# A change to a kernel

A Trainium2 kernel in raw Bass. Each change is traced through the code before it is run; then its result is given, and at the end why.

## The inputs

From the reference program:

~~~python
kernel_name = 'mk_adaln_d1_jaxref_r8_c2e7fd'
_drawn_inputs = setup_inputs
def setup_inputs(seed: int=0):
    np.random.seed(seed)
    _w = jnp.asarray
    def _L0_attn_setup():
        import jax, jax.numpy as jnp
        import numpy as np
        B, L, C = (2, 512, 128)
        H, WIN = (16, 128)
        D = C // H
        key = jax.random.key(seed)
        ks = jax.random.split(key, 9)
        s = 0.02
        return {'x': jax.random.normal(ks[0], (B, L, C), jnp.float32), 'wq': jax.random.normal(ks[1], (C, C), jnp.float32) * s, 'bq': jnp.zeros((C,), jnp.float32), 'wk': jax.random.normal(ks[2], (C, C), jnp.float32) * s, 'bk': jnp.zeros((C,), jnp.float32), 'wv': jax.random.normal(ks[3], (C, C), jnp.float32) * s, 'bv': jnp.zeros((C,), jnp.float32), 'wo': jax.random.normal(ks[4], (C, C), jnp.float32) * s, 'bo': jnp.zeros((C,), jnp.float32)}
    _L0_attn_in = _L0_attn_setup()
    def _L0_ffn_setup():
        import jax, jax.numpy as jnp
        import numpy as np
        W_SCALE = 0.02
        TOP_K = 2
        key = jax.random.key(seed)
        ks = jax.random.split(key, 5)
        B, S, H, I, E = (2, 128, 128, 512, 8)
        return {'x': jax.random.normal(ks[0], (B, S, H), dtype=jnp.float32), 'gate': jax.random.normal(ks[1], (H, E), dtype=jnp.float32) * W_SCALE, 'experts_w1': jax.random.normal(ks[2], (E, H, I), dtype=jnp.float32) * W_SCALE, 'experts_w2': jax.random.normal(ks[3], (E, I, H), dtype=jnp.float32) * W_SCALE, 'experts_w3': jax.random.normal(ks[4], (E, H, I), dtype=jnp.float32) * W_SCALE}
    _L0_ffn_in = _L0_ffn_setup()
    _L0_c = _w((lambda *s: np.random.randn(*s).astype(np.float32) * 0.05)(8, 128))
    _L0_wmod = _w((lambda *s: np.random.randn(*s).astype(np.float32) * 0.05)(128, 6 * 128) * 128 ** (-0.5))
    _d = {'L0_attn_x': _L0_attn_in['x'], 'L0_attn_wq': _L0_attn_in['wq'], 'L0_attn_bq': _L0_attn_in['bq'], 'L0_attn_wk': _L0_attn_in['wk'], 'L0_attn_bk': _L0_attn_in['bk'], 'L0_attn_wv': _L0_attn_in['wv'], 'L0_attn_bv': _L0_attn_in['bv'], 'L0_attn_wo': _L0_attn_in['wo'], 'L0_attn_bo': _L0_attn_in['bo'], 'L0_ffn_gate': _L0_ffn_in['gate'], 'L0_ffn_experts_w1': _L0_ffn_in['experts_w1'], 'L0_ffn_experts_w2': _L0_ffn_in['experts_w2'], 'L0_ffn_experts_w3': _L0_ffn_in['experts_w3'], 'L0_c': _L0_c, 'L0_wmod': _L0_wmod}
    _x0 = _d['L0_attn_x']
    _d['L0_attn_x'] = jax.random.normal(jax.random.fold_in(jax.random.key(seed), 1), (8, 256, 128), dtype=_x0.dtype)
    del _x0
    return _d
def setup_inputs(seed=0):
    import zlib
    import numpy as np
    out = dict(_drawn_inputs(seed))
    spreads = {'L0_attn_bq': (0.0, 0.8),
     'L0_attn_bk': (0.0, 0.8),
     'L0_attn_bv': (0.0, 0.8),
     'L0_attn_bo': (0.0, 0.323)}
    factors = {'L0_attn_wq': 8.0,
     'L0_attn_wk': 8.0,
     'L0_attn_wv': 8.0,
     'L0_attn_wo': 8.0,
     'L0_ffn_gate': 8.0,
     'L0_ffn_experts_w1': 8.0,
     'L0_ffn_experts_w2': 8.0,
     'L0_ffn_experts_w3': 8.0}
    for name, (base, spread) in spreads.items():
        noise = np.random.default_rng([zlib.crc32(name.encode()), seed]).standard_normal(out[name].shape)
        drawn = base * np.exp(spread * noise) if base else spread * noise
        out[name] = jnp.asarray(drawn.astype(out[name].dtype))
    for name, factor in factors.items():
        out[name] = (out[name] * factor).astype(out[name].dtype)
    return out
~~~

## The kernel

This version passes the check below. Parts that the changes do not touch are left out, as marked.

~~~python
from contextlib import ExitStack
import numpy as np
import concourse.bass as bass
from concourse import mybir
P = 128
ALU = mybir.AluOpType
ACT = mybir.ActivationFunctionType
AX = mybir.AxisListType
F32 = mybir.dt.float32
BF16 = mybir.dt.bfloat16
I32 = mybir.dt.int32
U32 = mybir.dt.uint32
# ... lines 13 to 30 left out
def adaln_attention_moe(nc, x, wq, bq, wk, bk, wv, bv, wo, bo, gate, w1, w2, w3, c, wmod, out):
    B, L, C = x.shape
    NT = B * L // P
    E, _, I = w1.shape
    NC = I // P
    NTOK = B * L
    TOPK = 2
    NTILE = (TOPK * NTOK - E) // P + E
    TRING = 3
    XRING = 5
    PAYRING = 3
# ... lines 42 to 45 left out
    NEARLY = -(-(TOPK * L * EB - E * (P - 1)) // P)
# ... lines 47 to 52 left out
    with ExitStack() as ctx:
# ... lines 54 to 59 left out
        y_d = nc.dram_tensor("y_d", [TOPK * NTOK + (E + NDUMMY) * P, C], F32, kind="Internal").ap()
# ... lines 61 to 65 left out
        ones_b = sb("ones_b", [P, P], BF16)
        iota_e = sb("iota_e", [P, E])
        iota_a = sb("iota_a", [P, NTILE])
        row_ids = sb("row_ids", [P, TOPK, NT], I32)
        blank = sb("blank", [P, E + NDUMMY, W])
        iotas = sb("iotas", [P, 64], I32)
        topf = sb("topf", [P, NT, TOPK])
        pick = sb("pick", [P, TOPK, NT, E], BF16)
        used = sb("used", [P, NT, E], BF16)
        before = sb("before", [P, NT + 1, E], BF16)
        dest = sb("dest", [P, B, TOPK, 2], I32)
        picked = sb("picked", [P, 2, TOPK, 2, E])
# ... lines 78 to 139 left out
        pay = sb("pay", [P, PAYRING, TOPK, 2, W])
# ... lines 141 to 143 left out
        topi = sb("topi", [P, NT, 8], U32)
        start = probs[:].rearrange("p k a h q -> p (k a h q)")
        wmod_sb = start[:, 0:6 * C]
        wraw = start[:, 6 * C:8 * C].rearrange("p (w c) -> p w c", c=C)
        used_moe = {"kd": 0, "qs": 0}
        moe_space = {"kd": kd[:].rearrange("p r h q t -> p (r h q t)").bitcast(F32), "qs": qs[:].rearrange("p r q t -> p (r q t)").bitcast(F32)}
        def moe_buf(where, ring, n):
            lo = used_moe[where]
            used_moe[where] += ring * n
            return moe_space[where][:, lo:lo + ring * n].rearrange("p (r c) -> p r c", c=n)
        w1_t = moe_buf("kd", TRING, I)
        w3_t = moe_buf("kd", TRING, I)
        w2_t = moe_buf("kd", TRING, I)
        gate_act = moe_buf("kd", TRING, I)
        hid = moe_buf("qs", TRING, I)
        xsT = moe_buf("qs", TRING, P)
        xs = moe_buf("qs", XRING, W)
        assert NC * P == I and all(used_moe[k] <= moe_space[k].shape[1] for k in used_moe)
        ybuf = probs[:].rearrange("p k a h q -> p (k a h q)")
        y01 = ybuf[:, 0:TOPK * NT * C].rearrange("p (k t c) -> p k t c", k=TOPK, c=C)
        comb = ybuf[:, TOPK * NT * C:(TOPK + 1) * NT * C].rearrange("p (t c) -> p t c", c=C)
        outb = ybuf[:, (TOPK + 1) * NT * C:(TOPK + 2) * NT * C].rearrange("p (t c) -> p t c", c=C)
        psA = ctx.enter_context(nc.psum_tensor("psA", [P, 2, 2, 512], F32))
        psB = ctx.enter_context(nc.psum_tensor("psB", [P, 2, 512], F32))
        psO = ctx.enter_context(nc.psum_tensor("psO", [P, 2, L], F32))
        psM = ctx.enter_context(nc.psum_tensor("psM", [P, 512], F32))
        psG, psU = (psA[:, 0, 0, :], psA[:, 1, 0, :]), (psA[:, 0, 1, :], psA[:, 1, 1, :])
        psX, psY = psB[:, 0, 0:P], psB[:, 1, 0:C]
        def stack_words(r):
            return kd[:, r].rearrange("p h q t -> p h (q t)").bitcast(F32)
# ... lines 174 to 182 stand in the diff
        h2_copied = [sem(f"h2_copied{r}") for r in range(PAYRING)]
        scattered = [sem(f"scattered{r}") for r in range(YRING)]
        s = {n: sem(n) for n in (
            "moe_w route_const iota_steps picks_ready rank_ps count_ps rank_read dest_ready list_steps list_ready wt_steps wt_exp mixed tail_steps blank_ready blanked "
            "xsT_first xsT_ps xsT_ready g_ps u_ps silu_ready hid_ready w1_ready w3_ready y_ps y_ready "
            "out_stored "
            "x_in0 x_in1 x_in2 c_in wmod_in0 wmod_in1 w_in wv_in wo_in consts masks zero_ready pair_ready cT_ps e_c silu_c silu_steps modT_ps modrow_ps modT_ok mod_steps mod_stored wqk_ok "
            "ln1_steps veps_ok rstd_ok stack_const0 stack_const1 vx_zero vx_ones "
            "xn_ready xnT_ps hT_ready qk_ps qkf_ready part_cast part1_cast resid_ready part2_ready v_ps v_ready "
            "scoresA rowmax half_max mT_ps mT_ready emin_ready m_in0 m_in1 "
            "scoresB exped masked pv o_ready oT_ps pad_ready den_steps normed aT_ps aT_ready op_ps t1_ready xg_ready x1_ready "
            "ln2_steps rs2_ready xn2_ready h2m_ready h2_ready h2T_ps h2T_ready lg_ps lg_ready top_ready"
        ).split()}
        y_in = [sem(f"y_in{i}") for i in range(len(ENDS) - 1)]
        out_ready = [sem(f"out_ready{i}") for i in range(len(ENDS) - 1)]
        mod_in = [sem(f"mod_in{b}") for b in range(B)]
        stack_in = [sem(f"stack_in{i}") for i in range(RING)]
        block = ctx.enter_context(nc.Block())
        y_t = y_d[0:TOPK * NTOK].rearrange("(k p t) c -> p k t c", k=TOPK, p=P)
        result_down = lambda n: (scattered[n % YRING], 16 * (n // YRING + 1))
        tok = lambda ap: ap.rearrange("b (t p) c -> p (b t) c", p=P)
        xs_put_by = lambda b: [(xs_put[r], 16 * 2 * TOPK * len(range(r, b, PAYRING))) for r in range(PAYRING)]
        NMOVES = (1 + H2) * NSLOT
        @block.sync
        def _(sp):
            def load_x(i, lo, hi):
                sp.dma_start(x_sb[:, lo:hi, :], tok(x)[:, lo:hi, :]).then_inc(s[f"x_in{i}"], 16)
            load_x(0, 0, 2)
            sp.dma_start(wraw[:, 0, :], wq).then_inc(s["w_in"], 16)
            sp.dma_start(wraw[:, 1, :], wk).then_inc(s["w_in"], 16)
# ... lines 213 to 247 left out
                sp.wait_ge(s["mod_steps"], 7)
                sp.dma_start(mod_d, modrow[:, 0:5, :].rearrange("b r c -> b (r c)")).then_inc(s["mod_stored"], 16)
            def broadcast_mod_rows(b):
                sp.wait_ge(s["mod_stored"], 16)
                sp.dma_start(mod_sb[:, b].rearrange("p r c -> p (r c)"), mod_d[b].partition_broadcast(P)).then_inc(mod_in[b], 16)
            def fill_blanks():
                sp.wait_ge(s["blank_ready"], 2)
                sp.dma_start(xs_d[E * CAP:XROWS].rearrange("(n p) w -> p n w", p=P), blank[:, E:]).then_inc(s["blanked"], 16)
                sp.dma_start(xs_d[0:E * CAP].rearrange("(e r) w -> r e w", r=CAP)[0:P], blank[:, 0:E]).then_inc(s["blanked"], 16)
            def copy_h2(b):
                sp.wait_ge(s["h2_ready"], b + 1)
                sp.dma_start(pay[:, b % PAYRING, 1, :, 0:C], pay[:, b % PAYRING, 0, :, 0:C]).then_inc(h2_copied[b % PAYRING], 16)
            def load_w2(n):
                if n >= TRING:
                    sp.wait_ge(s["y_ps"], n - TRING + 1)
                e = sp.value_load(tile_e[0:1, bass.ds(n, 1)], min_val=0, max_val=E - 1)
                sp.dma_start(w2_t[:, n % TRING].rearrange("p (k c) -> p k c", c=C),
                             w2[bass.ds(e, 1)].rearrange("e (k p) c -> p (e k) c", p=P)).then_inc(w2_in[n % TRING], 16)
            def load_xs(n):
                if n >= XRING:
                    sp.wait_ge(*result_down(n - XRING))
                row = sp.value_load(tile_row[0:1, bass.ds(n, 1)], min_val=0, max_val=XROWS - P)
                sp.dma_start(xs[:, n % XRING], xs_d[bass.ds(row, P), :]).then_inc(xs_in[n % XRING], 16)
            for step in range(-AHEAD, B + 1):
                if step == 0:
                    store_mod_rows()
                if RING <= step + AHEAD - 1 < B:
                    move_parts(step + AHEAD - 1)
                if 0 <= step + AHEAD < RING:
                    move_parts(step + AHEAD)
                if 2 <= step < 2 + E // 2:
# ... lines 279 to 285 stand in the diff
            sp.wait_ge(s["list_ready"], 2)
            sp.wait_ge(s["scoresB"], 2 * NPAIR * B)
            for n in range(TRING):
                load_w2(n)
            for done, count in xs_put_by(EB):
                sp.wait_ge(done, count)
            for n in range(XRING):
                load_xs(n)
            copy_h2(B - 2)
            for n in range(NTILE):
                if n + TRING < NTILE:
                    if n + TRING == NEARLY:
                        sp.wait_ge(s["list_ready"], 4)
                    load_w2(n + TRING)
                if n + XRING < NTILE:
                    if n + XRING == NEARLY:
                        sp.wait_ge(s["list_ready"], 4)
                        sp.wait_ge(s["blanked"], 32)
                        for done, count in xs_put_by(B):
                            sp.wait_ge(done, count)
                    load_xs(n + XRING)
                if n == 2:
                    copy_h2(B - 1)
            for n in range(NTILE - YRING, NTILE):
                sp.wait_ge(*result_down(n))
            for i, (lo, hi) in enumerate(zip(ENDS, ENDS[1:])):
                sp.dma_start(y01[:, 0, lo:hi], y_t[:, 0, lo:hi]).then_inc(y_in[i], 16)
            for i, (lo, hi) in enumerate(zip(ENDS, ENDS[1:])):
                sp.wait_ge(out_ready[i], 1)
                sp.dma_start(tok(out)[:, lo:hi], outb[:, lo:hi]).then_inc(s["out_stored"], 16)
            sp.wait_ge(s["out_stored"], 16 * len(out_ready))
        @block.scalar
        def _(act):
# ... lines 319 to 324 left out
            def fill_vx(r):
                v = vx[:, r].rearrange("p k q h c -> p (k q h c)")
                nc.scalar.copy(v, zero_f[:].broadcast_to([P, v.shape[1]])).then_inc(s["vx_zero"], 1)
            act.wait_ge(s["pair_ready"], 1)
            nc.scalar.copy(stack_words(0), one_pair[:].rearrange("p (h o) -> p h o", o=1).broadcast_to([P, H2, NPAIR * L // 2])).then_inc(s["stack_const0"], 1)
# ... lines 330 to 393 left out
            def aT_copy(b):
# ... lines 395 to 397 left out
                nc.scalar.copy(aT[:], late(b)[:, 0:L]).then_inc(s["aT_ready"], 1)
            def h2T_copy(b):
# ... lines 400 to 402 left out
                nc.scalar.copy(h2T[:], late(b)[:, 0:L]).then_inc(s["h2T_ready"], 1)
            def weights_exp(b):
                tt = slice(2 * b, 2 * b + 2)
                act.wait_ge(s["wt_steps"], b + 1)
                nc.scalar.activation(wts[:, 1, tt], wts[:, 0, tt], ACT.Exp).then_inc(s["wt_exp"], 1)
# ... lines 408 to 489 left out
        def _(pool):
# ... lines 491 to 546 left out
            def x1_sum(b):
                pool.wait_ge(s["t1_ready"], 2 * b + 2)
# ... lines 549 to 560 left out
            def h2_shift(b):
                r = b % PAYRING
                if b >= PAYRING:
                    pool.wait_ge(xs_put[r], 16 * 2 * TOPK * (b // PAYRING))
# ... lines 565 to 569 left out
            def put_rows(b, k, t):
                r = b % PAYRING
                pool.wait_ge(s["dest_ready"], 3 * b + 3)
                if k == 1:
                    pool.wait_ge(h2_copied[r], 16 * (b // PAYRING + 1))
                pool.indirect_dma_start(xs_d, bass.IndirectOffsetOnAxis(ap=dest[:, b, k, t:t + 1], axis=0),
                                        pay[:, r, k, t], None).then_inc(xs_put[r], 16)
            def weights_pow(b):
                tt = slice(2 * b, 2 * b + 2)
                pool.wait_ge(s["wt_steps"], b + 1)
                nc.gpsimd.tensor_tensor(wts[:, 1, tt], euler[:], wts[:, 0, tt], ALU.pow).then_inc(s["wt_exp"], 1)
            v = iotas[:]
            nc.gpsimd.iota(v[:, 0:E], [[1, E]], base=0, channel_multiplier=0).then_inc(s["iota_steps"], 1)
            nc.gpsimd.iota(v[:, E:E + NTILE], [[1, NTILE]], base=0, channel_multiplier=0).then_inc(s["iota_steps"], 1)
            nc.gpsimd.iota(row_ids[:], [[NTOK, TOPK], [1, NT]], base=0, channel_multiplier=NT).then_inc(s["iota_steps"], 1)
            pool.wait_ge(s["iota_steps"], 3)
            nc.gpsimd.tensor_copy(iota_e[:], v[:, 0:E]).then_inc(s["route_const"], 1)
            nc.gpsimd.tensor_copy(iota_a[:], v[:, E:E + NTILE]).then_inc(s["route_const"], 1)
            nc.gpsimd.memset(ones_b[:], 1.0).then_inc(s["route_const"], 1)
            nc.gpsimd.memset(upto[:], 0.0).then_inc(s["route_const"], 1)
            nc.gpsimd.memset(taken[:], 0.0).then_inc(s["route_const"], 1)
            nc.gpsimd.memset(euler[:], float(np.e)).then_inc(s["route_const"], 1)
            nc.gpsimd.memset(blank[:], 0.0).then_inc(s["blank_ready"], 1)
            pool.wait_ge(s["blank_ready"], 1)
            nc.gpsimd.iota(blank[:, :, C:C + 1].rearrange("p n o -> p (n o)").bitcast(I32), [[P, E + NDUMMY]], base=TOPK * NTOK,
                           channel_multiplier=1).then_inc(s["blank_ready"], 1)
            pool.wait_ge(s["route_const"], 6)
            nc.gpsimd.affine_select(out=tri[:], in_=ones_b[:], compare_op=ALU.is_gt, fill=0.0, base=0,
                                    pattern=[[1, P]], channel_multiplier=-1).then_inc(s["route_const"], 1)
            nc.gpsimd.tensor_scalar(before[:, 0, :], iota_e[:], float(CAP // P), 1.0, ALU.mult, ALU.add).then_inc(s["route_const"], 1)
            nc.gpsimd.tensor_scalar(part_tile[:, 0], iota_e[0:1], -float(CAP // P), 0.5 / P - 1.5, ALU.mult, ALU.add).then_inc(s["route_const"], 1)
            nc.gpsimd.tensor_scalar(part_tile[:, 1], iota_e[0:1], -float(CAP // P), -0.5 - 0.5 / P, ALU.mult, ALU.add).then_inc(s["route_const"], 1)
            for step in range(-AHEAD, B + 1):
                has = lambda b: 0 <= b < B
# ... lines 604 to 611 stand in the diff
                        x1_sum(step - 3)
                    if j % 2 == 1 and has(step - 1):
                        mask_probs(step - 1, j - 1)
                    if j == 2 and step > -AHEAD and has(step + AHEAD + 1):
                        ln1_rstd(step + AHEAD + 1)
                    if j == 4 and has(step - 3) and step - 3 < B - 1:
                        h2_scale(step - 3)
                    if j == 5 and has(step - 3) and step - 3 < B - 1:
                        h2_shift(step - 3)
                    if j == 4 and has(step - 2):
                        pad_term(step - 2)
                    if j == 7 and step > 1 - AHEAD and has(step + AHEAD):
                        part2(step + AHEAD)
                    if j == 6 and has(step - 1):
                        b = step - 1
                        pool.wait_ge(mod_in[b], 16)
                        pool.wait_ge(s["xn_ready"], b + 1)
                        xg(b)
            def scatter(n):
                if n == NEARLY:
                    for m in range(NEARLY - YRING, NEARLY):
                        pool.wait_ge(*result_down(m))
# ... lines 634 to 647 stand in the diff
                if n == 1:
                    weights_pow(B - 3)
                if n == 2:
                    ln2_rstd(B - 1)
                if n == 3:
                    put_rows(B - 3, 0, 0)
                if n == 4:
                    weights_pow(B - 2)
                    put_rows(B - 3, 0, 1)
                if n == 5:
                    weights_pow(B - 1)
                    put_rows(B - 3, 1, 1)
                if n == 6:
                    put_rows(B - 2, 0, 1)
                if n == 7:
                    put_rows(B - 2, 1, 1)
                if n == 8:
                    put_rows(B - 1, 0, 1)
                if n == 9:
                    put_rows(B - 1, 1, 1)
                scatter(n)
                if n == 4:
                    put_rows(B - 3, 1, 0)
                if n == 5:
                    put_rows(B - 2, 0, 0)
                if n == 6:
                    put_rows(B - 2, 1, 0)
                if n == 7:
                    put_rows(B - 1, 0, 0)
                if n == 8:
                    put_rows(B - 1, 1, 0)
        @block.vector
        def _(dve):
# ... lines 681 to 719 left out
            for r in range(1, RING):
                nc.vector.tensor_copy(stack_words(r), one_pair[:].rearrange("p (h o) -> p h o", o=1).broadcast_to([P, H2, NPAIR * L // 2])).then_inc(s["stack_const1"], 1)
# ... lines 722 to 774 left out
            def normalise_attn(b):
                dve.wait_ge(s["pad_ready"], b + 1)
                dve.wait_ge(s["oT_ps"], b + 1)
                ps = late(b)[:, 0:2 * L].rearrange("p (q r) -> p q r", r=VCOL)
# ... lines 779 to 785 left out
                nc.vector.tensor_tensor(
                    attn[:].rearrange("p t (q h d) -> p (t q) h d", h=H2, d=D),
                    ps[:, :, 0:16].rearrange("p q (h d) -> p q h d", d=D),
                    den[:, 2].rearrange("p t (q h o) -> p (t q) h o", h=H2, o=1).broadcast_to([P, 2 * NPAIR, H2, D]),
                    ALU.mult).then_inc(s["normed"], 1)
            def gate_attn(b):
# ... lines 792 to 795 left out
                nc.vector.tensor_tensor(t1[:], late(b)[:, 0:2 * C].rearrange("p (t c) -> p t c", c=C),
                                        mod_sb[:, b, 0:1, :].broadcast_to([P, 2, C]), ALU.mult).then_inc(s["t1_ready"], 2)
            def x1_last(b):
                dve.wait_ge(s["t1_ready"], 2 * b + 2)
# ... lines 800 to 802 left out
            def h2_last(b):
                dve.wait_ge(s["xn2_ready"], 2 * b + 2)
                dve.wait_ge(s["h2_ready"], b)
                nc.vector.tensor_tensor(h2m[:], xn2[:], mod_sb[:, b, 2:3, :].broadcast_to([P, 2, C]), ALU.mult).then_inc(s["h2m_ready"], 2)
                dve.wait_ge(s["h2m_ready"], 2 * b + 2)
                dve.wait_ge(xs_put[b % PAYRING], 16 * 2 * TOPK * (b // PAYRING))
                dve.wait_ge(s["h2T_ps"], b - PAYRING + 1)
                nc.vector.tensor_tensor(pay[:, b % PAYRING, 0, :, 0:C], h2m[:], mod_sb[:, b, 1:2, :].broadcast_to([P, 2, C]), ALU.add).then_inc(s["h2_ready"], 1)
# ... lines 811 to 816 left out
                for t in range(2):
                    last = nc.vector.bn_aggr(mv2[:, t, :], stats2[:, t, :])
                last.then_inc(s["ln2_steps"], 1)
                dve.wait_ge(s["ln2_steps"], 3 * b + 2)
                if b >= 1:
                    dve.wait_ge(s["rs2_ready"], b)
                nc.vector.tensor_scalar(ve2[:], mv2[:, :, 1], EPS, None, ALU.add).then_inc(s["ln2_steps"], 1)
            def ln2_normalise(b):
                dve.wait_ge(s["rs2_ready"], b + 1)
                if b >= 1:
                    dve.wait_ge(s["h2m_ready"], 2 * b)
                for t in range(2):
                    nc.vector.tensor_scalar(xn2[:, t], x_sb[:, 2 * b + t, :], mv2[:, t, 0:1], rs2[:, t:t + 1],
                                            ALU.subtract, ALU.mult).then_inc(s["xn2_ready"], 1)
            def logits_copy(b):
                dve.wait_ge(s["lg_ps"], b + 1)
                nc.vector.tensor_copy(lg[:, 2 * b:2 * b + 2, :],
                                      late(b)[:, 0:16].rearrange("p (t e) -> p t e", e=8)).then_inc(s["lg_ready"], 1)
            def top2(b):
                dve.wait_ge(s["lg_ready"], b + 1)
                for t in range(2 * b, 2 * b + 2):
                    last = nc.vector.max(top[:, t, :], lg[:, t, :])
                    last.then_inc(s["top_ready"], 1)
                dve.wait_ge(s["top_ready"], 4 * b + 2)
                for t in range(2 * b, 2 * b + 2):
                    nc.vector.max_index(topi[:, t, :], top[:, t, :], lg[:, t, :]).then_inc(s["top_ready"], 1)
                tt = slice(2 * b, 2 * b + 2)
                nc.vector.tensor_tensor(wts[:, 0, tt], top[:, tt, 1], top[:, tt, 0], ALU.subtract).then_inc(s["wt_steps"], 1)
                dve.wait_ge(s["top_ready"], 4 * b + 4)
                nc.vector.tensor_copy(topf[:, tt], topi[:, tt, 0:TOPK]).then_inc(s["picks_ready"], 1)
# ... lines 847 to 855 stand in the diff
                for i in range(2):
                    nc.vector.tensor_tensor(before[:, 2 * b + i + 1], before[:, 2 * b + i], used[:, 2 * b + i],
                                            ALU.add).then_inc(s["picks_ready"], 1)
                    dve.wait_ge(s["picks_ready"], 6 * b + 5 + i)
            def mix(b):
                tt, r = slice(2 * b, 2 * b + 2), b % PAYRING
                dve.wait_ge(s["wt_exp"], b + 1)
                nc.vector.tensor_scalar(wts[:, 2, tt], wts[:, 1, tt], 1.0, None, ALU.add).then_inc(s["mixed"], 1)
                dve.wait_ge(s["mixed"], 2 * b + 1)
                nc.vector.reciprocal(pay[:, r, 0, :, C + 1], wts[:, 2, tt]).then_inc(s["mixed"], 1)
                dve.wait_ge(s["mixed"], 2 * b + 2)
                nc.vector.tensor_tensor(pay[:, r, 1, :, C + 1], wts[:, 1, tt], pay[:, r, 0, :, C + 1], ALU.mult).then_inc(s["dest_ready"], 1)
            def place_rows(b):
                dve.wait_ge(s["rank_ps"], b + 1)
                if b >= 2:
                    dve.wait_ge(s["dest_ready"], 3 * b - 3)
                nc.vector.tensor_tensor(
                    picked[:, b % 2], pick[:, :, 2 * b:2 * b + 2],
                    rank_at(b).rearrange("p (o t e) -> p o t e", o=1, e=E).broadcast_to([P, TOPK, 2, E]), ALU.mult).then_inc(s["rank_read"], 1)
                nc.vector.tensor_copy(pay[:, b % PAYRING, :, :, C:C + 1].rearrange("p k t o -> p k (t o)").bitcast(I32),
                                      row_ids[:, :, 2 * b:2 * b + 2]).then_inc(s["dest_ready"], 1)
                mix(b)
                dve.wait_ge(s["rank_read"], b + 1)
                nc.vector.tensor_reduce(dest[:, b], picked[:, b % 2], AX.X, ALU.max).then_inc(s["dest_ready"], 1)
            list_count = [0]
            def list_done(ins):
                list_count[0] += 1
                ins.then_inc(s["list_steps"], 1)
                dve.wait_ge(s["list_steps"], list_count[0])
            def up_to(i, rows):
# ... lines 886 to 895 left out
            def tile_list(lo, n, to_next):
                at = slice(lo, lo + n)
                list_done(nc.vector.tensor_tensor(
                    passed[:, 0:n], upto[:, 3:4, E:].broadcast_to([1, n, E]),
                    iota_a[0:1, 0:n].rearrange("p (a o) -> p a o", o=1).broadcast_to([1, n, E]), ALU.is_le))
                nc.vector.tensor_reduce(list_sum[:, 0, 0:n], passed[:, 0:n], AX.X, ALU.add).then_inc(s["list_steps"], 1)
                list_count[0] += 1
                list_done(nc.vector.tensor_tensor(skipped[:, 0:n], passed[:, 0:n], to_next.rearrange("p (o e) -> p o e", o=1).broadcast_to([1, n, E]), ALU.mult))
                nc.vector.tensor_scalar(tile_e[:, at], list_sum[:, 0, 0:n], float(E - 1), None, ALU.min).then_inc(s["list_ready"], 1)
                list_done(nc.vector.tensor_reduce(list_sum[:, 1, 0:n], skipped[:, 0:n], AX.X, ALU.add))
                if lo == 0:
                    nc.vector.scalar_tensor_tensor(out=tile_row[:, at], in0=iota_a[0:1, 1:n + 1], scalar=float(P), in1=list_sum[:, 1, 0:n],
                                                   op0=ALU.mult, op1=ALU.add).then_inc(s["list_ready"], 1)
                else:
                    list_done(nc.vector.scalar_tensor_tensor(out=list_sum[:, 2, 0:n], in0=iota_a[0:1, 0:n], scalar=float(P), in1=list_sum[:, 1, 0:n],
                                                             op0=ALU.mult, op1=ALU.add))
                    nc.vector.scalar_tensor_tensor(out=tile_row[:, at], in0=tile_base[:, 0:1].broadcast_to([1, n]), scalar=1.0, in1=list_sum[:, 2, 0:n],
                                                   op0=ALU.mult, op1=ALU.add).then_inc(s["list_ready"], 1)
            def early_list():
                dve.wait_ge(s["count_ps"], 1)
                up_to(0, count_at(EB - 1))
                list_done(nc.vector.tensor_scalar(jump[:], upto[:, 0, E:], -float(P), float(CAP), ALU.mult, ALU.add))
                tile_list(0, NEARLY, jump[:])
                list_done(nc.vector.tensor_scalar(taken[:, 0, E:], upto[:, 3, E:], float(NEARLY), None, ALU.min))
                list_done(nc.vector.tensor_tensor(taken[:, 1, 0:E], taken[:, 0, E:], taken[:, 0, E - 1:2 * E - 1], ALU.subtract))
            def late_list():
                up_to(1, count_at(B - 1))
                list_done(nc.vector.scalar_tensor_tensor(out=tile_base[:, 0:E], in0=upto[:, 3, E:], scalar=-float(P), in1=count_at(B - 1),
                                                         op0=ALU.mult, op1=ALU.add))
                list_done(nc.vector.tensor_scalar(tile_base[:, E:], upto[:, 3, 2 * E - 1:], -float(P), float(E * CAP), ALU.mult, ALU.add))
                list_done(nc.vector.tensor_tensor(tile_jump[:], tile_base[:, 1:], tile_base[:, 0:E], ALU.subtract))
                tile_list(NEARLY, NLATE, tile_jump[:])
            for step in range(-AHEAD, B + 1):
                if step == -1:
# ... lines 930 to 939 stand in the diff
                        logits_copy(step - 4)
                        top2(step - 4)
                    if j == 3 and has(step - 3):
                        ln2_stats(step - 3)
                    if j == 4 and step == -AHEAD:
                        residual(0)
                        part2_first(0)
                        ln1_stats(1)
                    if j == 4 and has(step + AHEAD):
                        values(step + AHEAD)
                    if j == 6 and has(step - 2):
                        normalise_attn(step - 2)
                    if has(step):
# ... lines 953 to 962 stand in the diff
                        early_list()
                    if j == 1 and step > -AHEAD and has(step + AHEAD + 1):
                        ln1_stats(step + AHEAD + 1)
                    if j == 3 and has(step):
                        half_max(step, 0)
                    if j == 4 and has(step - 3):
                        ln2_normalise(step - 3)
                    if j == 4 and step - 3 == B - 1:
                        h2_last(step - 3)
                    if j == 5 and step > -AHEAD and has(step + AHEAD):
                        residual(step + AHEAD)
                    if j == 7 and step == 1 - AHEAD:
                        part2_first(1)
                    if j == 7 and has(step + AHEAD + 1):
                        normalise(step + AHEAD + 1)
            tail_count = [0]
            def step_done(ins):
                tail_count[0] += 1
                ins.then_inc(s["tail_steps"], 1)
                dve.wait_ge(s["tail_steps"], tail_count[0])
            def gate_hidden(m, r):
                dve.wait_ge(s["silu_ready"], m + 1)
                dve.wait_ge(s["u_ps"], m + 1)
                nc.vector.tensor_tensor(hid[:, r], psU[m % 2], gate_act[:, r], ALU.mult).then_inc(s["hid_ready"], 1)
            def expert(n):
                return dve.value_load(tile_e[0:1, bass.ds(n, 1)], min_val=0, max_val=E - 1)
            def w1_copy(n, r):
                if n >= TRING:
                    dve.wait_ge(s["g_ps"], n - TRING + 1)
                e = expert(n)
# ... lines 993 to 1004 left out
            for n in range(NTILE):
# ... lines 1006 to 1014 left out
                if n == 2:
                    place_rows(B - 3)
# ... lines 1017 to 1021 left out
                if n == 4:
                    logits_copy(B - 1)
                    top2(B - 1)
                    place_rows(B - 2)
                if n == 5:
                    place_rows(B - 1)
                    late_list()
            for i, (lo, hi) in enumerate(zip(ENDS, ENDS[1:])):
                tt = slice(lo, hi)
                dve.wait_ge(y_in[i], 32)
                step_done(nc.vector.tensor_tensor(comb[:, tt], y01[:, 0, tt], y01[:, 1, tt], ALU.add))
                v = comb[:, tt].rearrange("p (b t) c -> p b t c", t=2)
                step_done(nc.vector.tensor_tensor(v, v, mod_sb[:, lo // 2:hi // 2, 3:4, :].broadcast_to([P, (hi - lo) // 2, 2, C]), ALU.mult))
                nc.vector.tensor_tensor(outb[:, tt], comb[:, tt], x_sb[:, tt], ALU.add).then_inc(out_ready[i], 1)
        @block.tensor
        def _(pe):
# ... lines 1038 to 1043 left out
            def take_late(b, *release):
                if b < B - 1:
                    take_psM(*release)
                else:
                    for name, value in last_late[0]:
                        pe.wait_ge(s[name], value)
                    last_late[0] = release
# ... lines 1051 to 1114 left out
                    last = nc.tensor.matmul(psB[:, kt, h * L:(h + 1) * L], kd[0:SROWS + H2, r, h, j, kt * P:(kt + 1) * P],
                                            qs[0:SROWS + H2, r, j, :], start=True, stop=True)
                last.then_inc(s["scoresB"], 1)
            def weigh_values(b, i):
                half, piece = i // 4, i % 4
                h, kt = piece // 2, piece % 2
                if piece == 0:
                    pe.wait_ge(s["masked"], 8 * b + 4 * half + 4)
                    if half == 0:
                        pe.wait_ge(s["v_ready"], b + 1)
                    if half == 0 and b >= 1:
                        pe.wait_ge(s["o_ready"], b)
                    if half == 0 and b == 0:
                        pe.wait_ge(s["vx_ones"], 2)
                        pe.wait_ge(s["mod_steps"], 5)
                for g in range(4):
                    j = 4 * half + g
                    last = nc.tensor.matmul(psO[32 * g:32 * g + 32, half, :], vx[:, b % VRING, kt, j, h, :],
                                            probs[:, kt, j, h, :], start=(piece == 0), stop=(piece == 3))
                last.then_inc(s["pv"], 1)
            def o_T(b):
                pe.wait_ge(s["o_ready"], b + 1)
                take_late(b, ("normed", b + 1))
                for qt in range(2):
                    for half in range(2):
                        i = 2 * qt + half
                        last = nc.tensor.transpose(late(b)[:, i * P:(i + 1) * P], oS[:, half, qt * P:(qt + 1) * P], ident[:])
                last.then_inc(s["oT_ps"], 1)
            def attn_T(b):
                take_late(b, ("aT_ready", b + 1))
# ... lines 1145 to 1157 stand in the diff
                for t in range(2):
                    last = nc.tensor.transpose(late(b)[:, t * P:(t + 1) * P], pay[:, b % PAYRING, 0, t, 0:C], ident[:])
                last.then_inc(s["h2T_ps"], 1)
# ... lines 1161 to 1181 stand in the diff
                else:
                    take_late(b, ("rank_read", b + 1))
                rank_rows(b, count)
            for step in range(-AHEAD, B + 1):
                if step == -1:
                    mod_matmul()
# ... lines 1188 to 1197 stand in the diff
                        attn_T(step - 2)
                    if has(a):
                        scores_A(a, j)
                    if j == 0 and has(nxt):
                        xn_T(nxt)
                    if has(prev):
# ... lines 1204 to 1211 stand in the diff
                        project_qk(nxt)
                    if j == 3 and has(nxt):
                        project_v(nxt)
                    if j == 4 and has(a):
                        max_T(a, 0)
                    if j == 5 and has(step - 2):
                        o_T(step - 2)
                    if j == 7 and has(step - 3):
                        h2_T(step - 3)
                    if has(prev):
                        scores_B(prev, j, 1)
                    for i in {5: (0, 1), 6: (2,), 7: (3,)}.get(j, ()):
                        if has(prev):
                            weigh_values(prev, i)
                    for i in {1: (4,), 2: (5, 6), 3: (7,)}.get(j, ()):
                        if has(prev - 1):
                            weigh_values(prev - 1, i)
            for i in range(4, 8):
                weigh_values(B - 1, i)
            project_out(B - 2)
            logits(B - 3)
            o_T(B - 1)
            pe.wait_ge(s["rowmax"], NPAIR * B)
            pe.wait_ge(s["exped"], 2 * NPAIR * B)
            def xs_T(n, done="xsT_ps"):
                pe.wait_ge(xs_in[n % XRING], 16 * (n // XRING + 1))
                nc.tensor.transpose(psX, xs[:, n % XRING, 0:C], ident[:]).then_inc(s[done], 1)
            def up(m, r):
                pe.wait_ge(s["xsT_ready"], m + 1)
                for ps, w, ready, done in ((psG[m % 2], w1_t, "w1_ready", "g_ps"), (psU[m % 2], w3_t, "w3_ready", "u_ps")):
# ... lines 1242 to 1259 left out
            for n in range(NTILE):
# ... lines 1261 to 1266 left out
                if n == 1:
                    project_out(B - 1)
                    h2_T(B - 2)
                if n == 2:
                    rank_alone(B - 3)
                if n == 3:
                    logits(B - 2)
                    h2_T(B - 1)
                if n == 4:
                    logits(B - 1)
                    rank_alone(B - 2)
                if n == 5:
                    rank_alone(B - 1, count=True)
# ... lines 1280 to 1298 left out
~~~

## The check

Each version is built for the chip and then run in the instruction-level simulator with its race detector on. The run must end, and the outputs must be finite and agree with the reference within bounds. A version can fail by a data race, a semaphore race, a deadlock, NaN or inf, wrong values, a read of memory that it has not written, or a refusal by the build. The simulator fills memory that was never written with NaN and refuses most reads of bytes that still belong to an earlier tile.

## Change 1, to the kernel above

~~~diff
--- before.py
+++ after.py
@@ -174,9 +174,9 @@
         def late(b):
             return psO[:].rearrange("p h q -> p (h q)") if b == B - 1 else psM
         def rank_at(b):
-            return late(b)[:, 2 * E:4 * E]
+            return late(b)[:, 480:480 + 2 * E]
         def count_at(b):
-            return late(b)[0:1, 4 * E:5 * E]
+            return late(b)[0:1, 496:496 + E]
         xs_in = [sem(f"xs_in{r}") for r in range(XRING)]
         w2_in = [sem(f"w2_in{r}") for r in range(TRING)]
         xs_put = [sem(f"xs_put{r}") for r in range(PAYRING)]
@@ -279,7 +279,7 @@
                     load_experts(2 * (step - 2))
                 if 0 <= step < B:
                     broadcast_mod_rows(step)
-                if step == 1:
+                if step == 6:
                     fill_blanks()
                 if 0 <= step - 3 < B:
                     copy_h2(step - 3)
@@ -604,8 +604,10 @@
                 for j in range(NPAIR):
                     if 5 <= step < B and j >= 4:
                         put_rows(step - 5, (j - 4) // 2, j % 2)
-                    if step == B and j in (2, 4, 6):
-                        put_rows(3, (j - 2) // 4, j // 2 % 2 ^ 1)
+                    if step == B and 2 <= j <= 5:
+                        put_rows(3, (j - 2) // 2, j % 2)
+                    if step == B and j >= 6:
+                        put_rows(4, 0, j % 2)
                     if j == 3 and has(step - 3):
                         ln2_rstd(step - 3)
                     if j == 1 and has(step - 3) and step - 3 < B - 1:
@@ -634,14 +636,11 @@
                 pool.wait_ge(s["y_ready"], n + 1)
                 pool.indirect_dma_start(y_d, bass.IndirectOffsetOnAxis(ap=xs[:, n % XRING, C:C + 1].bitcast(I32), axis=0),
                                         ys[:, n % YRING], None).then_inc(scattered[n % YRING], 16)
-            put_rows(3, 1, 1)
-            put_rows(4, 0, 0)
+            put_rows(4, 1, 0)
             pad_term(B - 1)
-            put_rows(4, 0, 1)
+            put_rows(4, 1, 1)
             x1_sum(B - 2)
-            put_rows(4, 1, 0)
             ln2_rstd(B - 2)
-            put_rows(4, 1, 1)
             h2_scale(B - 2)
             h2_shift(B - 2)
             for n in range(NTILE):
@@ -847,9 +846,9 @@
                 dve.wait_ge(s["picks_ready"], 6 * b + 1)
                 if b == 0:
                     dve.wait_ge(s["route_const"], 10)
-                for k in range(TOPK):
-                    nc.vector.tensor_tensor(pick[:, k, tt], iota_e[:].rearrange("p (o e) -> p o e", o=1).broadcast_to([P, 2, E]),
-                                            topf[:, tt, k:k + 1].broadcast_to([P, 2, E]), ALU.is_equal).then_inc(s["picks_ready"], 1)
+                nc.vector.tensor_tensor(pick[:, :, tt], iota_e[:].rearrange("p (o q e) -> p o q e", o=1, q=1).broadcast_to([P, TOPK, 2, E]),
+                                        topf[:, tt].rearrange("p t (k o) -> p k t o", o=1).broadcast_to([P, TOPK, 2, E]),
+                                        ALU.is_equal).then_inc(s["picks_ready"], 2)
                 dve.wait_ge(s["picks_ready"], 6 * b + 3)
                 nc.vector.tensor_tensor(used[:, tt], pick[:, 0, tt], pick[:, 1, tt], ALU.add).then_inc(s["picks_ready"], 1)
                 dve.wait_ge(s["picks_ready"], 6 * b + 4)
@@ -930,10 +929,10 @@
                     mod_rows()
                 has = lambda b: 0 <= b < B
                 for j in range(NPAIR):
-                    if j == 1 and 5 <= step < B:
-                        place_rows(step - 5)
                     if j == 1 and has(step - 3):
                         gate_attn(step - 3)
+                    if j == 1 and step >= 5:
+                        place_rows(step - 5)
                     if j == 1 and step - 3 == B - 1:
                         x1_last(step - 3)
                     if j == 7 and step < B and has(step - 4):
@@ -953,10 +952,8 @@
                         row_max(step, j)
                     if j == 0 and has(step - 1):
                         half_max(step - 1, 1)
-                    if j == 0 and step == B:
-                        place_rows(3)
+                    if j == 2 and step == B:
                         logits_copy(4)
-                    if j == 2 and step == B:
                         top2(4)
                     if j == 4 and step == B:
                         place_rows(4)
@@ -1145,13 +1142,18 @@
                 for t in range(2):
                     last = nc.tensor.transpose(late(b)[:, t * P:(t + 1) * P], attn[:, t, :], ident[:])
                 last.then_inc(s["aT_ps"], 1)
-            def project_out(b):
+            def project_out(b, ranked=None):
                 if b == 0:
                     pe.wait_ge(s["wo_in"], 32)
-                take_late(b, ("t1_ready", 2 * b + 2))
+                if ranked is None:
+                    take_late(b, ("t1_ready", 2 * b + 2))
+                else:
+                    take_late(b, ("t1_ready", 2 * b + 2), ("rank_read", ranked + 1))
                 for t in range(2):
                     last = nc.tensor.matmul(late(b)[:, t * C:(t + 1) * C], aT[:, t * P:(t + 1) * P], wo_sb[:], start=True, stop=True)
                 last.then_inc(s["op_ps"], 1)
+                if ranked is not None:
+                    rank_rows(ranked)
             def h2_T(b):
                 pe.wait_ge(s["h2_ready"], b + 1)
                 take_late(b, ("h2T_ready", b + 1))
@@ -1161,21 +1163,16 @@
             def rank_rows(b, count=False):
                 pe.wait_ge(s["picks_ready"], 6 * b + 6)
                 if count:
-                    nc.tensor.matmul(late(b)[:, 4 * E:5 * E], ones_b[:], before[:, 2 * b + 2], start=True, stop=True).then_inc(s["count_ps"], 1)
+                    nc.tensor.matmul(late(b)[:, 496:496 + E], ones_b[:], before[:, 2 * b + 2], start=True, stop=True).then_inc(s["count_ps"], 1)
                 nc.tensor.matmul(rank_at(b), tri[:], used[:, 2 * b:2 * b + 2].rearrange("p t e -> p (t e)"), start=True, stop=False)
                 nc.tensor.matmul(rank_at(b), ones_b[:], before[:, 2 * b:2 * b + 2].rearrange("p t e -> p (t e)"),
                                  start=False, stop=True).then_inc(s["rank_ps"], 1)
-            def logits(b, ranked=None):
+            def logits(b):
                 pe.wait_ge(s["h2T_ready"], b + 1)
-                if ranked is None:
-                    take_late(b, ("lg_ready", b + 1))
-                else:
-                    take_late(b, ("lg_ready", b + 1), ("rank_read", ranked + 1))
+                take_late(b, ("lg_ready", b + 1))
                 for t in range(2):
                     last = nc.tensor.matmul(late(b)[:, 8 * t:8 * t + 8], h2T[:, t * P:(t + 1) * P], gate_sb[:], start=True, stop=True)
                 last.then_inc(s["lg_ps"], 1)
-                if ranked is not None:
-                    rank_rows(ranked)
             def rank_alone(b, count=False):
                 if count:
                     take_late(b, ("rank_read", b + 1), ("list_steps", 1))
@@ -1188,10 +1185,8 @@
                 a, nxt, prev = step, step + AHEAD, step - 1
                 has = lambda b: 0 <= b < B
                 for j in range(NPAIR):
-                    if j == 1 and 5 <= step < B:
-                        rank_alone(step - 5)
                     if j == 1 and has(step - 3):
-                        project_out(step - 3)
+                        project_out(step - 3, step - 5 if step >= 5 else None)
                     if j == 2 and has(prev):
                         max_T(prev, 1)
                     if j == 7 and has(step - 2):
@@ -1204,8 +1199,8 @@
                         scores_B(prev, j, 0)
                     if j == 6 and step < B and has(step - 4):
                         logits(step - 4)
-                    if j == 0 and step == B:
-                        logits(4, 3)
+                    if j == 2 and step == B:
+                        logits(4)
                     if j == 4 and step == B:
                         rank_alone(4, count=True)
                     if j == 2 and has(nxt):
~~~

### Trace

1. The hunks, in order.
- H1: `rank_at` moves from columns 16:32 to 480:496 of `late(b)`, and `count_at` from 32:40 to 496:504 (E = 8).
- H2: SP's `fill_blanks` moves from step 1 to step 6; it writes `xs_d` and raises `blanked`.
- H3, H4: Pool's `put_rows` for b = 3 and 4 move earlier; they touch `xs_d`, `xs_put`, `dest_ready`, `h2_copied`.
- H5: the two `is_equal` writes of `pick` become one, raising `picks_ready` by 2.
- H6, H7: on VectorE `place_rows(step - 5)` follows `gate_attn` and now runs at step 8 too; `logits_copy(4)` moves to j == 2.
- H8, H9: on TensorE the `ranked` argument moves from `logits` to `project_out`; `count` goes to columns 496:504.
- H10, H11: `rank_alone(step - 5)` folds into `project_out(step - 3, step - 5)`; `logits(4)` moves to j == 2.

2. Constants. B = 8, L = 256, NT = 16, NTOK = 2048, NTILE = (4096 - 8) // 128 + 8 = 39. The step loop runs to 8. CAP, EB, W and AHEAD are in lines left out; `before[:, 0]` uses `CAP // P`, so CAP is a number of rows per expert.

3. H1, geometry. `psM` is [P, 512] fp32; `psO` flattened is 2 × 256 = 512 fp32. Columns 480:504 fit in both. `project_out` writes 0:256, `logits` 0:16, so the new columns are disjoint from them. `o_T` writes all 0:512, but under its own `take_late`. Bounds close.

4. H1 and H9, accumulation. `rank_rows` starts with `start=True` on `tri` and adds the second matmul with `start=False`; the `count` matmul with `start=True` comes before both. The Trainium skill, "PSUM — Partial Sum Buffer", states that a first matmul clears the bits of the bank and not the data, so the `project_out` result in 0:256 survives. Values are right.

5. H8, bank conflict. In step 5, TensorE writes 0:256 for b = 2, raises `op_ps`, then writes 480:496 of the same bank `psM` for b = 0. Can VectorE's `gate_attn(2)` read 0:256 while the rank matmuls write? The printed read is `late(b)[:, 0:2 * C]`. Its waits are in lines 792 to 795, left out and not altered by the diff. No hunk adds a `rank_ps` wait there, and before the change rank(0) came ahead of `project_out(2)` with `place_rows(0)` ahead of `gate_attn(2)`. Now `place_rows`, which holds `dve.wait_ge(s["rank_ps"], b + 1)`, comes after `gate_attn`. The same page warns that a TensorE write and a VectorE read in one bank × quadrant collide even at disjoint columns. The old `logits(4, 3)` with `logits_copy(4)` after `place_rows(3)` avoided this order. The suspicion stays open on the printed lines, first at step 5, j == 1. It is possible on some schedules, since `picks_ready` ≥ 6 was met in step 4 and the rank matmuls follow at once.

6. H2, the DRAM writers. `fill_blanks` issues `sp.dma_start(xs_d[0:E * CAP].rearrange("(e r) w -> r e w", r=CAP)[0:P], blank[:, 0:E])`: rows e·CAP + 0..127 for each expert. `put_rows` issues `pool.indirect_dma_start(xs_d, ...dest[:, b, k, t:t + 1]...)`. The destination is the rank: `before[:, 0] = e·CAP/P + 1` summed over 128 partitions by `ones_b` gives e·CAP + 128, plus earlier counts. Real rows therefore start at e·CAP + 128, past the blank rows. The first blank DMA covers `xs_d[E * CAP:XROWS]`, also outside the real rows provided no expert overflows CAP. The bytes written are disjoint.

7. H2, ordering. Is either DMA ordered against the other? `put_rows` waits only on `dest_ready` and `h2_copied`. The only printed wait on `blanked` is SP's at `n + XRING == NEARLY`. `h2_copied` is a different DMA, and the Trainium skill, "DMA: Bandwidth & Descriptors", states that completion is not FIFO per issuing engine. In the new version what keeps blanks and scatters apart is step 6's disjoint rows. The first scatter now runs in step 5, before the blanks; with disjoint rows this changes nothing. Readers: early tiles use `iota_a[0:1, 1:n + 1]` × P, which starts at row 128; late tiles load behind `blanked` ≥ 32. The read side closes on that wait. `blank_ready` ≥ 2 is long met at step 6.

8. H3, H4. Step 8: j = 2..5 give (3,0,0), (3,0,1), (3,1,0), (3,1,1); j = 6, 7 give (4,0,0), (4,0,1); the tail gives (4,1,0), (4,1,1). Each appears once, so `xs_put[0]` reaches 128 and `xs_put[1]` reaches 128 as before. `put_rows(3,0,0)` needs `dest_ready` ≥ 12 from `place_rows(3)` at VectorE j == 1. `put_rows(3,1,0)` needs `h2_copied[0]` ≥ 32 from SP step 6. `put_rows(4,0,0)` at j == 6 needs `dest_ready` ≥ 15 from `place_rows(4)` at j == 4, whose `mix` needs `wt_exp` ≥ 5; the caller of `weights_exp(4)` is left out. `h2_shift(5)` waits `xs_put[2]` ≥ 64 from step 7. No cycle shows.

9. H5. Output `pick[:, :, tt]` is [P, 2, 2, 8]; both inputs broadcast to that shape, three free dims, all SBUF from partition 0, as with the `picked` product. One increment of 2 takes `picks_ready` from 6b + 1 to 6b + 3, which the next wait names. No printed wait asks for 6b + 2. `t1_ready` already takes an increment of 2 from VectorE. The counts hold.

10. H6, H10, psM hand-over. Steps 5 to 8 rank b = 0 to 3, each once; b = 4 follows by `rank_alone(4, count=True)`. The release list after `project_out(2, 0)` is `t1_ready` ≥ 6 and `rank_read` ≥ 1, both raised at VectorE j == 1. In the loop step − 3 ≤ 5, so both b and `ranked` use `psM`. At step 8 `rank_rows(3)` needs `picks_ready` ≥ 24 from `top2(3)` at step 7, j == 7. TensorE blocks there ahead of `scores_B(7, 1, ·)`, but VectorE's step 7 work depends only on earlier TensorE work. No deadlock.

11. H7, H11. `logits(4)` at j == 2 needs `h2T_ready` ≥ 5, from ScalarE's `h2T_copy(4)`, which follows `h2_T(4)` of step 7. Its place against `max_T(7, 1)` is after it in program order, and `logits_copy(4)` at VectorE j == 2 releases the bank for `rank_alone(4)` at j == 4. `rank_ps` and `rank_read` keep the order 4 then 5. This closes.

12. Weighing. Counts, shapes, DRAM rows and hand-overs close. What remains is step 5: after `op_ps` is raised, TensorE writes columns 480:496 of `psM` while `gate_attn` reads columns 0:256 of that bank, and the one printed `rank_ps` wait now stands after the read. The bytes differ, so values would stay right apart from the collision, but no printed line orders the two accesses to the bank. The forecast is a PSUM bank conflict, first met at step 5, j == 1.

Verdict before the run: it fails with a data race (chance of passing: 22 in 100).

### Result

The version failed with a data race.

~~~text
PsumBankConflict: PSUM bank conflict (core 0): DVE READ(psM) and the earlier PE WRITE(psM) both use PSUM bank 7, partitions 0-31, and nothing orders them: the earlier instruction is PE instruction #506 and engine DVE is only synchronized with PE instructions through #504.
Prior Instruction I-6069 :  PE Matmult out=[dt.float32@psM_set+480:[[512, 128], [1, 16]]] in=[dt.bfloat16@before_set:[[136, 128], [1, 16]], dt.bfloat16@ones_b_set:[[128, 128], [1, 128]]] start_tensor_calc=False stop_tensor_calc=True tile_size=(128, 128) tile_position=(0, 0)  update:S[rank_ps]++1
Current Instruction I-4023 : DVE TensorTensor out=[dt.float32@t1_set:[[256, 128], [1, 256]]] in=[dt.float32@psM_set:[[512, 128], [1, 256]], dt.float32@mod_sb_set+1280:[[5120, 128], [0, 2], [1, 128]]] op=AluOpType.mult  update:S[t1_ready]+=2
~~~

## Trying a fix

Steps 5 and 12 found it. The message's earlier write is PE #506, the `start=False` matmul of `rank_rows` into psM+480. VectorE is synchronised only through #504, `project_out`'s last matmul, when `gate_attn` reads psM+0. One repair is to order that read after `rank_ps`; moving columns within bank 7 is none.

~~~diff
--- before.py
+++ after.py
@@ -931,4 +931,6 @@
                 for j in range(NPAIR):
                     if j == 1 and has(step - 3):
+                        if step >= 5:
+                            dve.wait_ge(s["rank_ps"], step - 4)
                         gate_attn(step - 3)
                     if j == 1 and step >= 5:
~~~

At steps 5 to 8, `rank_ps` >= `step - 4` is raised by the last matmul after `project_out`, so `gate_attn` reads a quiet bank. TensorE needs only picks made one step earlier and does not wait for this read first, so no cycle appears. The tail call of `gate_attn` stays untouched. The remaining risk is a second fault hidden by this one, in the moved scatters at step 8 or the later blank fill. Chance of passing: 83 in 100.

The patched version passed the check.

The pass confirms that waiting for `rank_ps` before `gate_attn` orders the read after both rank matmuls. This cures the fault in the simulator's check; the patched version was not run on a chip. `gate_attn` can no longer overlap those matmuls. Raising `op_ps` from a matmul issued after the rank matmuls would be another place. The forecast's "tail call of `gate_attn`" guesses at left-out lines. The moved scatters and blank fill passed only together with the rest.

## Why change 1 failed

The Trainium skill, "PSUM — Partial Sum Buffer", gives the rule: two engines on one bank × quadrant collide even at disjoint columns, raising an error and corrupting reads. A chip would be harmed whenever the two overlap (not run). Before the change, the rank matmuls came ahead of `project_out`, from `rank_alone(step - 5)` at steps 5 to 7 and from `logits(4, 3)` at step 8. They left `rank_read` as a release, so `take_late`, through the left-out body of `take_psM`, held `project_out` back until VectorE had read the ranks. No rank matmul stood between `op_ps` and the read in `gate_attn`.

The trace in hindsight. Step 5 decided it, with the right pair: rank matmuls after `op_ps` against `gate_attn`'s read of `psM`. It rested on `gate_attn`'s left-out waits, which the message settled.

Step 12 holds: the failing version's one printed `rank_ps` wait stands after the read. One clause of step 9 is false: the `picked` product is not all SBUF, since it reads `rank_at(b)` from PSUM. The comparison holds for the three free dims and the start partition, and the slip did not affect the verdict.

Steps 6 and 7 rested on the left-out CAP, step 8 on the left-out caller of `weights_exp`, step 10 on the left-out body of `take_psM`, step 11 on left-out `h2T_copy` waits. The patched version keeps those lines unchanged, and its pass settles them for the simulator's check only.

To carry over. When matmuls are appended behind the one that raises a semaphore and write the same PSUM bank and quadrant, even at other columns, check that every VectorE or ScalarE access released by that semaphore is ordered against the appended matmuls, either before them or after them.
